# A change to a kernel

A Trainium2 kernel in raw Bass. Each change is traced through the code before it is run; then its result is given, and at the end why.

## The inputs

The reference program's inputs, by name, type and shape:

~~~text
L0_attn_u: float32 [2, 512, 256]
L0_attn_in_proj_kernel: float32 [256, 1288]
L0_attn_conv1d_weight: float32 [768, 4]
L0_attn_conv1d_bias: float32 [768]
L0_attn_dt_bias: float32 [8]
L0_attn_A_log: float32 [8]
L0_attn_D: float32 [8]
L0_attn_norm_weight: float32 [512]
L0_attn_out_proj_kernel: float32 [512, 256]
L0_ffn_in_gamma: float32 [256]
L0_ffn_in_beta: float32 [256]
L0_ffn_agg_w: float32 [256, 256]
L0_ffn_agg_b: float32 [256]
L0_ffn_pn_gamma: float32 [256]
L0_ffn_pn_beta: float32 [256]
L0_ffn_d1_w: float32 [256, 1024]
L0_ffn_d1_b: float32 [1024]
L0_ffn_d2_w: float32 [1024, 256]
L0_ffn_d2_b: float32 [256]
L0_ffn_bc_w: float32 [256, 256]
L0_ffn_bc_b: float32 [256]
L0_ffn_gate_w: float32 [256, 256]
L0_ffn_gate_b: float32 [256]
L0_ffn_out_gamma: float32 [256]
L0_ffn_out_beta: float32 [256]
~~~

## The kernel

This version passes the check below. Parts that the changes do not touch are left out, as marked.

~~~python
from contextlib import ExitStack
import concourse.bass as bass
from concourse import mybir
F32 = mybir.dt.float32
BF16 = mybir.dt.bfloat16
AX = mybir.AxisListType
ALU = mybir.AluOpType
ACT = mybir.ActivationFunctionType
P = 128
def macaron_program(nc: bass.Bass, a, out):
    NB, L, D = a["u"].shape
    KT = D // P
    NT = NB * L // P
    NC = L // P
    DI, CW = a["out_proj"].shape[0], a["conv_w"].shape[1]
    NH = a["D"].shape[0]
    HD = DI // NH
# ... lines 18 to 20 left out
    H = a["d1_w"].shape[1]
    HT = H // P
    STEPS = 4
    PAIRS = NT // 2
    LAST = [NC * (b + 1) - 1 for b in range(NB)]
    ORDER = LAST + [i for i in range(NT) if i not in LAST]
    EPS_LN, EPS_FFN = 1e-5, 1e-6
    with ExitStack() as ctx:
        def sb(name, shape, dt=F32):
            return ctx.enter_context(nc.sbuf_tensor(name, shape, dt))
        def sem(name):
            return ctx.enter_context(nc.semaphore(name))
# ... lines 33 to 36 left out
        bank = [x[:, :] for x in banks]
        x_sb = [sb(f"x{n}", [P, NT, D]) for n in range(3)]
        x_sb.append(x_sb[0])
        xn = sb("xn", [P, NT, D])
        xnT = sb("xnT", [P, KT, NT * P])
        ident = sb("ident", [P, P])
        ones = sb("ones", [P, P])
        avg = sb("avg", [P, P])
        tri = sb("tri", [P, P])
        after = sb("after", [P, P])
# ... lines 47 to 50 left out
        w_gate = sb("w_gate", [P, KT, D])
        w_agg = sb("w_agg", [P, KT, D])
        w_bc = sb("w_bc", [P, KT, D])
        w_d1 = sb("w_d1", [P, 3, KT, H], BF16)
        w_d2 = sb("w_d2", [P, 3, HT, D], BF16)
        conv_w = sb("conv_w", [P, CT, CW])
        row_gate_b = sb("row_gate_b", [1, D])
        gam = sb("gam", [P, D])
        bet = sb("bet", [P, D])
        head_par = sb("head_par", [P, 3, NH])
        ROWS = [("in_gamma", KT), ("in_beta", KT), ("agg_b", KT), ("pn_gamma", KT), ("pn_beta", KT),
                ("d2_b", KT), ("d1_b", HT), ("norm_w", XT), ("conv_b", CT), ("bc_b", KT)]
        row_at, n_rows = {}, 0
        for name, n in ROWS:
            row_at[name] = (n_rows, n)
            n_rows += n
        rows = sb("rows", [n_rows, P])
        cols = sb("cols", [P, n_rows])
        def col(name):
# ... lines 70 to 97 stand in the diff
        lastT = sb("lastT", [P, KT, NB])
        lastg = sb("lastg", [P, KT, NB])
        th = sb("th", [P, 2 * (STEPS + 1), KT, NB])
# ... lines 101 to 103 left out
        TC = NB + 2
# ... lines 105 to 107 left out
        hp = sb("hp", [P, HT, 3, NB], BF16)
        hrest = sb("hrest", [P, HT, NB])
# ... lines 110 to 124 left out
        hr = sb("hr", [P, HT, NB])
        hb = sb("hb", [P, HT, NB])
        hg = sb("hg", [P, HT, NB])
        c1 = sb("c1", [P, HT])
        cv = sb("cv", [P, 3, L])
        flat_cv = cv[:, :, :].rearrange("p t n -> p (t n)")
        uT = flat_cv[:, 0:2 * DI].rearrange("p (s t n) -> p s t n", s=2, n=P)
        usq = flat_cv[:, 2 * DI:3 * DI]
# ... lines 133 to 140 stand in the diff
        dte = sb("dte", [P, NT, NH])
        dtl = sb("dtl", [P, NT, NH])
        dt = sb("dt", [P, NT, NH])
# ... lines 144 to 151 left out
        R = sb("R", [P, 2, NH, P])
        E = sb("E", [P, 2, NH, P])
        M = E
# ... lines 155 to 161 left out
        S_first = x_sb[0][:, :, :].rearrange("p t n -> p (t n)").rearrange("p (s n) -> p s n", n=DI)
        yo = sb("yo", [P, 2, DI])
        Sd = yo
        yd = sb("yd", [P, 2, DI])
# ... lines 166 to 177 stand in the diff
        last_ps, last_mid, last_done, agg_ps, th_done, consts16 = map(
            sem, "last_ps last_mid last_done agg_ps th_done consts16".split())
        tg_done, t_hi, t_left, t_mid, t_lo, mean_ps, mu_done, dc_done, sq_done, var_ps, vs_done, rs_done = map(
            sem, "tg_done t_hi t_left t_mid t_lo mean_ps mu_done dc_done sq_done var_ps vs_done rs_done".split())
        gW_done, c1_done, mgW_done, h_ps, hs_done, hc_done, hr_done, hb_done, gelu_done, h_hi, h_left, h_mid, h_lo = map(
            sem, "gW_done c1_done mgW_done h_ps hs_done hc_done hr_done hb_done gelu_done h_hi h_left h_mid h_lo".split())
        d2_ps, thb_done, dsum_done, bcol_ps, bcol_done, b_hi, b_left, b_mid, b_lo, bdiag_done, bc_ps = map(
            sem, "d2_ps thb_done dsum_done bcol_ps bcol_done b_hi b_left b_mid b_lo bdiag_done bc_ps".split())
        ob_done, o_done, og_done, xb_done, x_done = map(sem, "ob_done o_done og_done xb_done x_done".split())
        dt_ps, dt_v, dt_n, dt_e, dt_l, dt_done, ea_done, dA_done, cs_ps, cs_done, rest_done, exps_done, wd_done = map(
            sem, "dt_ps dt_v dt_n dt_e dt_l dt_done ea_done dA_done cs_ps cs_done rest_done exps_done wd_done".split())
        proj_ps, tap0_done, conv_done, xc_done, z_ps, sz_done = map(
            sem, "proj_ps tap0_done conv_done xc_done z_ps sz_done".split())
        R_done, seg_ready, E_done, M_done, G_ps, GT_done, Bt_ps, Bt_done = map(
            sem, "R_done seg_ready E_done M_done G_ps GT_done Bt_ps Bt_done".split())
        xt_ps, xt_done, xdt_done, xw_done, xD_done, st_ps, Sd_done, S_done = map(
            sem, "xt_ps xt_done xdt_done xw_done xD_done st_ps Sd_done S_done".split())
        y_ps, yoff_ps, yo_done, yd_done, xo_done, u_done, ss_done, se_done, sr_done = map(
            sem, "y_ps yoff_ps yo_done yd_done xo_done u_done ss_done se_done sr_done".split())
        uT_ps, uT_done, out_ps, x2_done, stored = map(
            sem, "uT_ps uT_done out_ps x2_done stored".split())
# ... lines 199 to 201 left out
        def as_row(v):
            return v.rearrange("(o n) -> o n", o=1)
        def every_partition(v):
# ... lines 205 to 213 stand in the diff
        STATE_WITH = {CT + 2 + n: n for n in range(NC - 1)}
        Z_ORDER = ORDER
        def state(i):
            n = STATES.index(i)
            return S_first[:, n, :] if n < NT // 2 else S_more[:, n - NT // 2, :]
        def offs(p):
            return sum(i % NC > 0 for i in ORDER[:p])
        THOUGHT_AT = NB + 1
        STEP_AT = {THOUGHT_AT + 1 + s: s for s in range(STEPS)}
        @block.sync
# ... lines 224 to 234 stand in the diff
            sp.dma_start(w_out[:, :, :], a["out_proj"].rearrange("(t p) n -> p t n", p=P)).then_inc(ld_out, 16)
            for p, i in enumerate(ORDER):
                sp.wait_ge(x_done, NT + p + 1)
                sp.dma_start(out_tiles[:, i, :], x_sb[3][:, i, :]).then_inc(stored, 16)
            sp.wait_ge(stored, all_of(NT))
        @block.gpsimd
        def _(pool):
            for t, v in ((ident, 0.0), (ones, 1.0), (avg, 1.0 / D), (tri, 1.0), (after, 1.0), (mhalf, -0.5), (zero, 0.0)):
                pool.memset(t[:, :], v).then_inc(consts_zeroed, 1)
            pool.wait_ge(consts_zeroed, 7)
            pool.affine_select(out=ident[:, :], in_=ident[:, :], compare_op=ALU.not_equal, fill=1.0, base=0,
# ... lines 246 to 252 left out
            def ln_rstd(k):
                pool.wait_ge(ve_done, k + 1)
                n = slice(bn_before[k], bn_before[k + 1])
                inv_root(rstd[:, n], ve[:, n], len(LN_TILES[k])).then_inc(rstd_done, 1)
            def thought_rstd(n):
                pool.wait_ge(vs_done, n + 1)
                inv_root(rs[:, :], vs[:, :], NB).then_inc(rs_done, 1)
            def add_beta(x, part):
                pool.wait_ge(beta_ready, 1)
                pool.tensor_tensor(x[:, part, :], x[:, part, :],
                                   bet[:, :].unsqueeze(1).to_broadcast([P, part.stop - part.start, D]), ALU.add).then_inc(xb_done, 1)
            pool.wait_ge(consts_done, 3)
            pool.tensor_copy(identb[:, :], ident[:, :]).then_inc(consts16, 1)
            pool.tensor_copy(onesb[:, :], ones[:, :]).then_inc(consts16, 1)
# ... lines 267 to 281 stand in the diff
                pool.tensor_tensor(R[:, p % 2, :, :], dA[:, ORDER[p], :].unsqueeze(2).to_broadcast([P, NH, P]),
                                   tri[:, :].unsqueeze(1).to_broadcast([P, NH, P]), ALU.mult).then_inc(R_done, 1)
            def per_head(dst, src, w):
                return pool.tensor_tensor(dst.rearrange("p (h q) -> p h q", h=NH), src.rearrange("p (h q) -> p h q", h=NH),
                                          w.unsqueeze(2).to_broadcast([P, NH, HD]), ALU.mult)
            def x_dt(p):
                i = ORDER[p]
# ... lines 289 to 313 left out
            for p in range(NT):
# ... lines 315 to 318 left out
                if p in STEP_AT:
                    thought_rstd(STEPS + STEP_AT[p])
                if ORDER[p] % NC > 0:
                    pool.wait_ge(yo_done, offs(p) + 1)
                    pool.wait_ge(xD_done, p + 1)
                    pool.tensor_tensor(xD[:, p % 2, :], xD[:, p % 2, :], yo[:, p % 2, :], ALU.add).then_inc(xo_done, 1)
                if p + 1 < NT:
                    x_D(p + 1)
                if p >= 1:
                    ln_rstd(IN2[p - 1])
                    if p - 1 in LAST2:
                        ln_rstd(LAST2[p - 1])
# ... lines 331 to 347 stand in the diff
            act.dma_start(gam[:, :], every_partition(a["out_gamma"])).then_inc(ld_aff, 16)
            act.dma_start(bet[:, :], every_partition(a["out_beta"])).then_inc(ld_aff, 16)
# ... lines 350 to 386 stand in the diff
            act.activation(dte[:, :, :], dtn[:, :, :], ACT.Exp).then_inc(dt_e, 1)
            act.wait_ge(dt_e, 1)
            act.activation(dtl[:, :, :], dte[:, :, :], ACT.Ln, bias=ones[:, 0:1]).then_inc(dt_l, 1)
            act.wait_ge(ld_conv, 16)
            act.wait_ge(cols_ready, 1)
            def tap0(n):
# ... lines 393 to 396 left out
                act.activation(cv[:, n % 3, :], bank[(2, 3, 4)[n % 3]], ACT.Identity,
                               bias=col("conv_b")[:, ct:ct + 1], scale=conv_w[:, ct, CW - 1:CW]).then_inc(tap0_done, 1)
# ... lines 399 to 467 left out
                gate2(p)
        @block.tensor
        def _(pe):
# ... lines 471 to 498 stand in the diff
                for b in range(NB):
                    for t in range(KT):
                        last = pe.matmul(bank[5][:, t * NB + b:t * NB + b + 1], xnn[:, b, t * P:(t + 1) * P], ident[:, P - 1:P],
# ... lines 502 to 508 stand in the diff
                        last = pe.matmul(bank[5][:, 4 + m * NB:4 + (m + 1) * NB], w_agg[:, t, m * P:(m + 1) * P], lastg[:, t, :],
                                         start=(t == 0), stop=(t == KT - 1))
                last.then_inc(agg_ps, 1)
            def variance(n):
                pe.wait_ge(sq_done, n + 1)
                for t in range(KT):
                    last = pe.matmul(bank[5][:, 8:8 + NB], avg[:, :], sq[:, t, :], start=(t == 0), stop=(t == KT - 1))
                last.then_inc(var_ps, 1)
            def up(f, s):
                n, at = STEPS * f + s, (STEPS + 1) * f + s
                pe.wait_ge(th_done, at + 1)
                for t in range(KT):
                    last = pe.matmul(bank[5][:, 8:8 + NB], avg[:, :], th[:, at, t, :], start=(t == 0), stop=(t == KT - 1))
# ... lines 522 to 528 stand in the diff
                    if f == 0 and m == HT // 2:
                        variance(n)
                    for c in range(3):
                        for t in range(KT):
                            moving = tp[:, t, :, 0:(TC if n == 0 else NB)]
                            last = pe.matmul(bank[4][:, m * 3 * TC:m * 3 * TC + width], w_d1[:, c, t, m * P:(m + 1) * P], moving,
                                             start=(c == 0 and t == 0), stop=(c == 2 and t == KT - 1))
                last.then_inc(h_ps, 1)
            def down(f, s):
# ... lines 538 to 544 stand in the diff
                            last = pe.matmul(bank[5][:, 16 + m * 3 * NB:16 + (m + 1) * 3 * NB], w_d2[:, c, t, m * P:(m + 1) * P],
                                             hp[:, t, :, :].rearrange("p c b -> p (c b)"),
                                             start=(c == 0 and t == 0), stop=(c == 2 and t == HT - 1))
                last.then_inc(d2_ps, 1)
            def spread_columns(f):
                pe.wait_ge(ld_bc, 16)
                at = (STEPS + 1) * f + STEPS
                pe.wait_ge(th_done, at + 1)
                for m in range(KT):
                    for t in range(KT):
                        last = pe.matmul(bank[5][:, 4 + m * NB:4 + (m + 1) * NB], w_bc[:, t, m * P:(m + 1) * P], th[:, at, t, :],
                                         start=(t == 0), stop=(t == KT - 1))
                last.then_inc(bcol_ps, 1)
            def spread_rows(f):
                pe.wait_ge(bdiag_done, 3 * (f + 1))
                for b in range(NB):
                    for t in range(KT):
                        for c in range(3):
                            last = pe.matmul(bank[4][:, b * D + t * P:b * D + (t + 1) * P], onesb[:, :], bdiag[:, c, t * NB + b, :],
                                             start=(c == 0), stop=(c == 2))
                last.then_inc(bc_ps, 1)
            thought_in(0)
            thought_agg(0)
# ... lines 568 to 584 stand in the diff
            for i in range(NT):
                for t in range(KT):
                    last = pe.matmul(bank[5][:, i * NH:(i + 1) * NH], xnT[:, t, i * P:(i + 1) * P], w_in[:, t, base:base + NH],
                                     start=(t == 0), stop=(t == KT - 1))
            last.then_inc(dt_ps, 1)
# ... lines 590 to 596 stand in the diff
                for t in range(KT):
                    last = pe.matmul(bank[(2, 3, 4)[n % 3]], w_in[:, t, DI + ct * P:DI + (ct + 1) * P], xnT[:, t, b * L:(b + 1) * L],
                                     start=(t == 0), stop=(t == KT - 1))
                last.then_inc(proj_ps, 1)
            def gate_z(n):
# ... lines 602 to 604 left out
                for t in range(KT):
                    last = pe.matmul(bank[6], xnT[:, t, i * P:(i + 1) * P], w_in[:, t, 0:DI],
                                     start=(t == 0), stop=(t == KT - 1))
                last.then_inc(z_ps, 1)
# ... lines 609 to 613 left out
            def turn_x(i):
# ... lines 615 to 617 left out
                for t in range(XT):
                    last = pe.transpose(bank[i % 2][:, t * P:(t + 1) * P], xc[:, t, i * P:(i + 1) * P], ident[:, :])
# ... lines 620 to 649 left out
            def segments(p):
# ... lines 651 to 653 left out
                for j in range(2):
                    last = pe.matmul(bank[2 + j], after[:, :], R[:, p % 2, :, :].rearrange("p h l -> p (h l)")[:, j * 512:(j + 1) * 512],
# ... lines 656 to 677 left out
            def within_chunk(p):
# ... lines 679 to 684 left out
                for h in range(NH):
                    last = pe.matmul(bank[6][:, h * HD:(h + 1) * HD], M[:, p % 2, h, :], xdt[:, p % 2, h * HD:(h + 1) * HD],
                                     start=True, stop=True)
                last.then_inc(y_ps, 1)
            def turn_u(p):
# ... lines 690 to 694 left out
                for t in range(XT):
                    last = pe.transpose(bank[0][:, t * P:(t + 1) * P], yd[:, p % 2, t * P:(t + 1) * P], ident[:, :])
                last.then_inc(uT_ps, 1)
            def project_out(p):
# ... lines 699 to 702 left out
                else:
                    pe.wait_ge(sg2_done, p - 1)
                for t in range(XT):
                    last = pe.matmul(bank[1][:, 0:D], uT[:, p % 2, t, :], w_out[:, t, :],
                                     start=(t == 0), stop=(t == XT - 1))
# ... lines 708 to 714 stand in the diff
                last.then_inc(xnT2_ps, 1)
            def gate2(p):
                tok = slice(ORDER[p] * P, (ORDER[p] + 1) * P)
# ... lines 718 to 720 left out
                else:
                    pe.wait_ge(sg2_done, p)
                for t in range(KT):
                    pe.matmul(bank[1][:, 0:D], xnT[:, t, tok], w_gate[:, t, :], start=(t == 0), stop=False)
                pe.matmul(bank[1][:, 0:D], ones[0:1, :], row_gate_b[:, :], start=False, stop=True).then_inc(gate2_ps, 1)
# ... lines 726 to 760 left out
        def _(dve):
            def ln_stats(k, src, wait):
                tiles = LN_TILES[k]
                at = bn_before[k]
                for n, i in enumerate(tiles):
                    wait(i)
                    dve.bn_stats(bn[:, at + n, :], src(n, i)).then_inc(bn_done, 1)
                for n, i in enumerate(tiles):
                    dve.wait_ge(bn_done, at + n + 1)
                    dve.bn_aggr(mv[:, at + n, :], bn[:, at + n, :]).then_inc(ag_done, 1)
                dve.wait_ge(ag_done, bn_before[k + 1])
                dve.tensor_scalar(ve[:, at:bn_before[k + 1]], mv[:, at:bn_before[k + 1], 1], LN_EPS[k], None, ALU.add).then_inc(ve_done, 1)
# ... lines 773 to 790 stand in the diff
                dve.wait_ge(cols_ready, 1)
                at, _ = row_at["pn_gamma"]
                both = cols[:, at:at + 2 * KT].rearrange("p (c t) -> p t c", c=2)
                dve.tensor_copy(tp[:, :, 0, NB:TC], both).then_inc(gb_parts, 1)
                dve.wait_ge(gb_parts, 1)
                dve.tensor_tensor(gb_rest[:, :, :], both, tp[:, :, 0, NB:TC], ALU.subtract).then_inc(gb_parts, 1)
# ... lines 797 to 799 left out
                dve.tensor_tensor(tp[:, :, 2, NB:TC], gb_rest[:, :, :], tp[:, :, 1, NB:TC], ALU.subtract).then_inc(gb_parts, 2)
# ... lines 801 to 806 left out
            def thought_first(f):
                dve.wait_ge(agg_ps, f + 1)
                at = (STEPS + 1) * f
                dve.tensor_tensor(th[:, at, :, :], bank[5][:, 4:4 + KT * NB].rearrange("p (t b) -> p t b", t=KT), wide(col("agg_b")),
                                  ALU.add).then_inc(th_done, 1)
            def step_parts(f, s):
                n, at = STEPS * f + s, (STEPS + 1) * f + s
# ... lines 814 to 826 left out
            def step_mean(f, s):
                n, at = STEPS * f + s, (STEPS + 1) * f + s
# ... lines 829 to 878 left out
            def step_end(f, s):
                n, at = STEPS * f + s, (STEPS + 1) * f + s
# ... lines 881 to 886 left out
            def vector_parts(f):
# ... lines 888 to 895 left out
                dve.tensor_tensor(brest[:, :, :], bcol[:, :, :], bp[:, 0, :, :], ALU.subtract).then_inc(b_left, 1)
# ... lines 897 to 899 left out
                dve.tensor_tensor(bp[:, 2, :, :], brest[:, :, :], bp[:, 1, :, :], ALU.subtract).then_inc(b_lo, 1)
            def vector_diagonals(f):
                dve.wait_ge(b_lo, f + 1)
                dve.wait_ge(consts16, 2)
                for c in range(3):
# ... lines 905 to 912 stand in the diff
            def out_centred(k):
# ... lines 914 to 979 stand in the diff
            dve.tensor_tensor(dtv[:, :, :], bank[5][:, 0:N64].rearrange("p (t h) -> p t h", t=NT), by_tile(head_par[:, 0, :]),
                              ALU.add).then_inc(dt_v, 1)
            dve.wait_ge(dt_v, 1)
            flat = lambda v: v[:, :, :].rearrange("p t h -> p (t h)")
            dve.scalar_tensor_tensor(out=flat(dtn), in0=flat(dtv), scalar=-1.0, in1=flat(dtv), op0=ALU.mult, op1=ALU.min).then_inc(dt_n, 1)
            dve.wait_ge(dt_l, 1)
            dve.scalar_tensor_tensor(out=flat(dt), in0=flat(dtv), scalar=0.0, in1=flat(dtl), op0=ALU.max, op1=ALU.add).then_inc(dt_done, 1)
            dve.wait_ge(dt_done, 1)
            dve.wait_ge(ea_done, 1)
            dve.scalar_tensor_tensor(out=dA[:, :, :], in0=dt[:, :, :], scalar=-1.0, in1=by_tile(ea[:, :]), op0=ALU.mult,
                                     op1=ALU.mult).then_inc(dA_done, 1)
            heads = lambda v: v.rearrange("p (h q) -> p h q", h=NH)
            def convolve(n):
                b, ct = divmod(n, CT)
                dve.wait_ge(tap0_done, n + 1)
                for k in range(1, CW):
                    dst = cv[:, n % 3, k:L]
# ... lines 997 to 1040 left out
            def masked(p):
# ... lines 1042 to 1044 left out
                dve.tensor_tensor(GT[:, p % 2, :], bank[1][:, 0:P], tri[:, :], ALU.mult).then_inc(GT_done, 1)
            def weights(p):
                dve.wait_ge(E_done, p + 1)
                dve.wait_ge(GT_done, p + 1)
                dve.tensor_tensor(M[:, p % 2, :, :], E[:, p % 2, :, :], GT[:, p % 2, :].unsqueeze(1).to_broadcast([P, NH, P]), ALU.mult)\
                   .then_inc(M_done, 1)
            def residual(p):
                i = ORDER[p]
                dve.wait_ge(out_ps, p + 1)
                dve.wait_ge(sr_done, p + 1)
                dve.scalar_tensor_tensor(out=x_sb[2][:, i, :], in0=bank[1][:, 0:D], scalar=sr[:, i:i + 1],
                                         in1=x_sb[1][:, i, :], op0=ALU.mult, op1=ALU.add).then_inc(x2_done, 1)
# ... lines 1057 to 1070 stand in the diff
                    dve.tensor_tensor(o[:, i, :], o[:, i, :], xn[:, i, :], ALU.add).then_inc(o_done, 1)
            masked(0)
            weights(0)
            for p in range(NT):
                i, j = ORDER[p], p % 2
# ... lines 1076 to 1131 left out
            ln_stats(OUT2, tiles_of(o), lambda i: dve.wait_ge(o_done, PAIRS + ORDER.index(i) + 1))
            out_centred(OUT2)
            gated_2(range(NT // 2, NT))
# ... lines 1135 to 1141 stand in the diff
    "out_proj": "L0_attn_out_proj_kernel", "in_gamma": "L0_ffn_in_gamma", "in_beta": "L0_ffn_in_beta", "agg_w": "L0_ffn_agg_w",
    "agg_b": "L0_ffn_agg_b", "pn_gamma": "L0_ffn_pn_gamma", "pn_beta": "L0_ffn_pn_beta", "d1_w": "L0_ffn_d1_w",
    "d1_b": "L0_ffn_d1_b", "d2_w": "L0_ffn_d2_w", "d2_b": "L0_ffn_d2_b", "bc_w": "L0_ffn_bc_w", "bc_b": "L0_ffn_bc_b",
# ... lines 1145 to 1162 left out
~~~

## The check

Each version is built for the chip and then run in the instruction-level simulator with its race detector on. The run must end, and the outputs must be finite and agree with the reference within bounds. A version can fail by a data race, a semaphore race, a deadlock, NaN or inf, wrong values, a read of memory that it has not written, or a refusal by the build. The simulator fills memory that was never written with NaN and refuses most reads of bytes that still belong to an earlier tile. The race detector takes semaphore waits and drains, with what follows from them, as order. Queue order serves between TensorE's matmuls and transposes, except in the row-tile case below; on another engine it does not order a compute instruction's write after an earlier compute instruction's read, whatever the distance. It also counts as data races, when nothing orders them, two engines on one PSUM bank and 32-partition quadrant, reads included; two matmuls from different row tiles of one tiling mode into one bank and quadrant; and two Pool instructions in which different Q7 cores both read or both write the same 16 partitions, the cores being counted from each operand's start partition. A wait on an engine's compute instruction covers its earlier compute instructions. Most reads of SBUF or PSUM bytes last written under another tensor's name are refused, padding included.

## Change 1, to the kernel above

~~~diff
--- before.py
+++ after.py
@@ -70,28 +70,29 @@
             at, n = row_at[name]
             return cols[:, at:at + n]
         OTHERS = [i for i in range(NT) if i not in LAST]
-        HALF = [list(range(NT // 2)), list(range(NT // 2, NT))]
-        LN = [("in", 0, LAST, EPS_LN), ("last", 0, LAST, EPS_FFN), ("in", 1, OTHERS, EPS_LN),
-              ("out", 0, HALF[0], EPS_FFN), ("out", 0, HALF[1], EPS_FFN),
-              ("mamba", 0, HALF[0], EPS_LN),
-              ("mamba", 1, HALF[1], EPS_LN)]
+        PAIR = [[2 * g, 2 * g + 1] for g in range(PAIRS)]
+        LN = [("in", LAST, EPS_LN), ("last", LAST, EPS_FFN), ("in", OTHERS, EPS_LN)]
+        OUT1, MAMBA = {}, {}
+        for kind, g in (("out", 0), ("out", 1), ("mamba", 0), ("out", 2), ("mamba", 1), ("out", 3), ("mamba", 2), ("mamba", 3)):
+            (OUT1 if kind == "out" else MAMBA)[g] = len(LN)
+            LN.append((kind, PAIR[g], EPS_FFN if kind == "out" else EPS_LN))
         IN2, LAST2 = {}, {}
         for p, i in enumerate(ORDER):
             IN2[p] = len(LN)
-            LN.append(("in", 1, [i], EPS_LN))
+            LN.append(("in", [i], EPS_LN))
             if i in LAST:
                 LAST2[p] = len(LN)
-                LN.append(("last", 1, [i], EPS_FFN))
+                LN.append(("last", [i], EPS_FFN))
         OUT2 = len(LN)
-        LN += [("out", 1, ORDER[:NT // 2], EPS_FFN), ("out", 1, ORDER[NT // 2:], EPS_FFN)]
-        LN_TILES = [g[2] for g in LN]
-        LN_EPS = [g[3] for g in LN]
-        MAMBA_LN = 5
+        LN += [("out", ORDER[:NT // 2], EPS_FFN), ("out", ORDER[NT // 2:], EPS_FFN)]
+        LN_TILES = [g[1] for g in LN]
+        LN_EPS = [g[2] for g in LN]
         bn_before = [sum(len(t) for t in LN_TILES[:k]) for k in range(len(LN_TILES) + 1)]
         bn = sb("bn", [P, bn_before[-1], 6])
         mv = sb("mv", [P, bn_before[-1], 2])
         ve = sb("ve", [P, bn_before[-1]])
         rstd = sb("rstd", [P, bn_before[-1]])
+        nb = sb("nb", [P, NT])
         xnn = sb("xnn", [P, NB, D])
         sz = sb("sz", [P, NT, DI])
         sg, o = sz[:, :, 0:D], sz[:, :, D:2 * D]
@@ -133,8 +134,11 @@
         bdiag = sb("bdiag", [P, 3, KT * NB, P], BF16)
         xc = sb("xc", [P, CT, NB * L])
         flat_xc = xc[:, :, :].rearrange("p t n -> p (t n)")
-        raw = [flat_xc[:, 0:KT * H], flat_xc[:, KT * H:2 * KT * H]]
-        left = flat_xc[:, 2 * KT * H:3 * KT * H]
+        raw = [flat_xc[:, q * KT * H // 2:(q + 1) * KT * H // 2] for q in range(4)]
+        def part(q, c):
+            w = (w_d1, w_d2)[q // 2][:, c, :, :].rearrange("p t n -> p (t n)")
+            n = KT * H // 2
+            return w[:, q % 2 * n:(q % 2 + 1) * n]
         N64 = NT * NH
         dtv = sb("dtv", [P, NT, NH])
         dtn = sb("dtn", [P, NT, NH])
@@ -166,12 +170,12 @@
         ss = sb("ss", [P, NT])
         se = sb("se", [P, NT])
         sr = sb("sr", [P, NT])
-        ld_x, ld_x2, ld_rows, ld_chain, ld_d1, ld_d2, ld_gate, ld_bc, ld_aff, ld_head, ld_in, ld_conv, ld_out = map(
-            sem, "ld_x ld_x2 ld_rows ld_chain ld_d1 ld_d2 ld_gate ld_bc ld_aff ld_head ld_in ld_conv ld_out".split())
+        ld_x, ld_x2, ld_rows, ld_agg, ld_d, ld_gate, ld_bc, ld_aff, ld_head, ld_in, ld_conv, ld_out = map(
+            sem, "ld_x ld_x2 ld_rows ld_agg ld_d ld_gate ld_bc ld_aff ld_head ld_in ld_conv ld_out".split())
         consts_zeroed, consts_done, rows_T, cols_ready, gamma_ready, beta_ready, out_scaled = map(
             sem, "consts_zeroed consts_done rows_T cols_ready gamma_ready beta_ready out_scaled".split())
-        bn_done, ag_done, ve_done, rstd_done, xn_done, xnn_done = map(
-            sem, "bn_done ag_done ve_done rstd_done xn_done xnn_done".split())
+        bn_done, ag_done, ve_done, rstd_done, nb_done, xn_last, xn_others, xn_mamba, xn2_done, xnn_done = map(
+            sem, "bn_done ag_done ve_done rstd_done nb_done xn_last xn_others xn_mamba xn2_done xnn_done".split())
         xnT_ps, xnT_done, gate_ps, sg_done = map(sem, "xnT_ps xnT_done gate_ps sg_done".split())
         xnT2_ps, xnT2_done, gate2_ps, sg2_done = map(sem, "xnT2_ps xnT2_done gate2_ps sg2_done".split())
         w_hi, w_left, w_mid, w_lo, gb_parts, gb_left = map(sem, "w_hi w_left w_mid w_lo gb_parts gb_left".split())
@@ -205,9 +209,6 @@
             return as_row(v).to_broadcast([P, v.shape[0]])
         def all_of(n):
             return 16 * n
-        XN_ORDER = LAST + OTHERS, list(range(NT)), ORDER
-        def xn_ready(r, i):
-            return NT * r + XN_ORDER[r].index(i) + 1
         STATES = [i for i in range(NT) if i % NC < NC - 1]
         Z_WITH = {1 + n: n for n in range(NT - 2)}
         TURN_WITH = {CT + 1 + i: i for i in range(NC)}
@@ -224,11 +225,17 @@
         def _(sp):
             for i in LAST:
                 sp.dma_start(x_sb[0][:, i, :], x_tiles[:, i, :]).then_inc(ld_x, 16)
-            sp.dma_start(raw[0].rearrange("p (t n) -> p t n", t=KT), a["d1_w"].rearrange("(t p) n -> p t n", p=P)).then_inc(ld_d1, 16)
-            sp.dma_start(w_agg[:, :, :], a["agg_w"].rearrange("(t p) n -> p t n", p=P)).then_inc(ld_chain, 16)
-            sp.dma_start(raw[1].rearrange("p (t n) -> p t n", t=HT), a["d2_w"].rearrange("(t p) n -> p t n", p=P)).then_inc(ld_d2, 16)
+            for name, n in ROWS[0::2]:
+                at, _ = row_at[name]
+                sp.dma_start(rows[at:at + n, :], a[name].rearrange("(t p) -> t p", p=P)).then_inc(ld_rows, 16)
+            sp.dma_start(w_agg[:, :, :], a["agg_w"].rearrange("(t p) n -> p t n", p=P)).then_inc(ld_agg, 16)
+            for t in range(KT):
+                sp.dma_start(raw[t], a["d1_w"][t * P:(t + 1) * P, :]).then_inc(ld_d, 16)
             for b in range(NB):
                 sp.dma_start(x_sb[0][:, NC * b:LAST[b], :], x_tiles[:, NC * b:LAST[b], :]).then_inc(ld_x2, 16)
+            for h in range(2):
+                rows_of = a["d2_w"][h * H // 2:(h + 1) * H // 2, :]
+                sp.dma_start(raw[2 + h].rearrange("p (t n) -> p t n", n=D), rows_of.rearrange("(t p) n -> p t n", p=P)).then_inc(ld_d, 16)
             sp.dma_start(w_gate[:, :, :], a["gate_w"].rearrange("(t p) n -> p t n", p=P)).then_inc(ld_gate, 16)
             sp.dma_start(w_bc[:, :, :], a["bc_w"].rearrange("(t p) n -> p t n", p=P)).then_inc(ld_bc, 16)
             sp.dma_start(w_in[:, :, :], a["in_proj"].rearrange("(t p) n -> p t n", p=P)).then_inc(ld_in, 16)
@@ -267,15 +274,33 @@
             ln_rstd(0)
             ln_rstd(1)
             for s in range(STEPS):
+                thought_rstd(s)
+                if s == 0:
+                    ln_rstd(2)
+                    at = bn_before[2]
+                    for n, i in enumerate(OTHERS):
+                        pool.tensor_scalar(xn[:, i, :], x_sb[0][:, i, :], mv[:, at + n, 0:1], rstd[:, at + n:at + n + 1],
+                                           ALU.subtract, ALU.mult).then_inc(xn_others, 1)
                 if s == 1:
-                    ln_rstd(2)
-                thought_rstd(s)
-                if s == 2:
-                    pool.wait_ge(xn_done, NT)
-                    for h in HALF:
-                        add_beta(x_sb[0], slice(h[0], h[-1] + 1))
-            for k in range(3, MAMBA_LN + 2):
-                ln_rstd(k)
+                    pool.wait_ge(xn_others, len(OTHERS))
+                    for g in range(PAIRS):
+                        add_beta(x_sb[0], slice(2 * g, 2 * g + 2))
+            def add_xn(g):
+                pair = slice(2 * g, 2 * g + 2)
+                pool.wait_ge(ob_done, 2 * g + 2)
+                pool.tensor_tensor(o[:, pair, :], o[:, pair, :], xn[:, pair, :], ALU.add).then_inc(o_done, 1)
+            add_xn(0)
+            add_xn(1)
+            ln_rstd(OUT1[0])
+            add_xn(2)
+            ln_rstd(OUT1[1])
+            ln_rstd(MAMBA[0])
+            add_xn(3)
+            ln_rstd(OUT1[2])
+            ln_rstd(MAMBA[1])
+            ln_rstd(OUT1[3])
+            ln_rstd(MAMBA[2])
+            ln_rstd(MAMBA[3])
             def seg_moving(p):
                 if p >= 2:
                     pool.wait_ge(seg_ready, p - 1)
@@ -331,17 +356,17 @@
                 pool.wait_ge(se_done, p + 1)
                 inv_root(sr[:, ORDER[p]:ORDER[p] + 1], se[:, ORDER[p]:ORDER[p] + 1], 1).then_inc(sr_done, 1)
                 if p >= 4:
-                    pool.wait_ge(xn_done, 2 * NT + p - 3)
+                    pool.wait_ge(xn2_done, p - 3)
                     add_beta(x_sb[2], slice(ORDER[p - 4], ORDER[p - 4] + 1))
             ln_rstd(IN2[NT - 1])
             for p in range(NT - 4, NT):
-                pool.wait_ge(xn_done, 2 * NT + p + 1)
+                pool.wait_ge(xn2_done, p + 1)
                 add_beta(x_sb[2], slice(ORDER[p], ORDER[p] + 1))
             ln_rstd(OUT2)
             ln_rstd(OUT2 + 1)
         @block.scalar
         def _(act):
-            for name, n in ROWS:
+            for name, n in ROWS[1::2]:
                 at, _ = row_at[name]
                 act.dma_start(rows[at:at + n, :], a[name].rearrange("(t p) -> t p", p=P)).then_inc(ld_rows, 16)
             act.dma_start(row_gate_b[:, :], as_row(a["gate_b"])).then_inc(ld_gate, 16)
@@ -350,37 +375,45 @@
             for n, name in enumerate(("dt_bias", "A_log", "D")):
                 act.dma_start(head_par[:, n, :], every_partition(a[name])).then_inc(ld_head, 16)
             act.dma_start(conv_w[:, :, :], a["conv_w"].rearrange("(t p) k -> p t k", p=P)).then_inc(ld_conv, 16)
-            def turn(r, pairs):
-                for g in pairs:
-                    n = PAIRS * r + g
-                    act.wait_ge(xnT_ps, n + 1)
-                    act.activation(xnT[:, :, 2 * P * g:2 * P * (g + 1)], bank[n % 2].rearrange("p (t n) -> p t n", t=KT),
-                                   ACT.Copy).then_inc(xnT_done, 1)
-            def gate(f, g):
-                act.wait_ge(gate_ps, PAIRS * f + g + 1)
-                act.activation(sg[:, 2 * g:2 * g + 2, :], bank[(2, 3, 6, 7)[g]].rearrange("p (t n) -> p t n", t=2),
-                               ACT.Tanh, scale=0.5).then_inc(sg_done, 1)
-            def split(n, ld, parts):
-                act.wait_ge(ld, 16)
-                act.activation(parts(0), raw[n], ACT.Copy).then_inc(w_hi, 1)
-                act.wait_ge(w_left, n + 1)
-                act.activation(parts(1), left, ACT.Copy).then_inc(w_mid, 1)
+            def turn(r, g):
+                n = PAIRS * r + g
+                act.wait_ge(xnT_ps, n + 1)
+                act.activation(xnT[:, :, 2 * P * g:2 * P * (g + 1)], bank[n % 2].rearrange("p (t n) -> p t n", t=KT),
+                               ACT.Copy).then_inc(xnT_done, 1)
+            def gate(i):
+                act.wait_ge(gate_ps, i + 1)
+                act.activation(sg[:, i, :], bank[(2, 3, 6, 7)[i % 4]][:, 0:D], ACT.Tanh, scale=0.5).then_inc(sg_done, 1)
             def gelu(n):
                 act.wait_ge(hb_done, n + 1)
                 act.activation(hg[:, :, :], hb[:, :, :], ACT.Gelu).then_inc(gelu_done, 1)
-            split(0, ld_d1, lambda c: w_d1[:, c, :, :].rearrange("p t n -> p (t n)"))
-            split(1, ld_d2, lambda c: w_d2[:, c, :, :].rearrange("p t n -> p (t n)"))
+            for n in range(2):
+                for q in (2 * n, 2 * n + 1):
+                    act.wait_ge(ld_d, all_of(q + 1))
+                    act.activation(part(q, 0), raw[q], ACT.Copy).then_inc(w_hi, 1)
+                for q in (2 * n, 2 * n + 1):
+                    act.wait_ge(w_left, q + 1)
+                    act.activation(part(q, 1), raw[q], ACT.Copy).then_inc(w_mid, 1)
             for s in range(STEPS):
                 gelu(s)
                 if s == 1:
-                    turn(0, range(PAIRS))
-                if s == 2:
-                    gate(0, 0)
-                if s == 3:
-                    gate(0, 1)
-                    gate(0, 2)
-            gate(0, 3)
-            turn(1, range(PAIRS))
+                    for g in range(PAIRS):
+                        turn(0, g)
+                if s >= 2:
+                    gate(s - 2)
+            for i in range(2, NT):
+                gate(i)
+            def normalise_pair(g):
+                at = bn_before[MAMBA[g]]
+                act.wait_ge(o_done, g + 1)
+                for n, i in enumerate(PAIR[g]):
+                    act.wait_ge(nb_done, g + 1)
+                    act.activation(xn[:, i, :], x_sb[1][:, i, :], ACT.Identity, bias=nb[:, i:i + 1], scale=rstd[:, at + n:at + n + 1])\
+                       .then_inc(xn_mamba, 1)
+            normalise_pair(0)
+            for g in range(1, PAIRS):
+                normalise_pair(g)
+                turn(1, g - 1)
+            turn(1, PAIRS - 1)
             act.wait_ge(ld_head, all_of(3))
             act.activation(ea[:, :], head_par[:, 1, :], ACT.Exp).then_inc(ea_done, 1)
             act.wait_ge(dt_n, 1)
@@ -471,28 +504,30 @@
             pe.wait_ge(consts_done, 3)
             pe.wait_ge(ld_rows, all_of(len(ROWS)))
             pe.transpose(bank[5][:, 0:n_rows], rows[:, :], ident[0:n_rows, 0:n_rows]).then_inc(rows_T, 1)
-            def turn(r, pairs):
-                for g in pairs:
-                    n = PAIRS * r + g
-                    if n >= 2:
-                        pe.wait_ge(xnT_done, n - 1)
-                    for i in (2 * g, 2 * g + 1):
-                        pe.wait_ge(xn_done, xn_ready(r, i))
-                        for t in range(KT):
-                            last = pe.transpose(bank[n % 2][:, t * 2 * P + (i % 2) * P:t * 2 * P + (i % 2 + 1) * P],
-                                                xn[:, i, t * P:(t + 1) * P], ident[:, :])
-                    last.then_inc(xnT_ps, 1)
-            def gates(f, g):
-                if g == 0:
+            def turn(r, g):
+                n = PAIRS * r + g
+                if n >= 2:
+                    pe.wait_ge(xnT_done, n - 1)
+                if r == 1:
+                    pe.wait_ge(xn_mamba, 2 * g + 2)
+                else:
+                    pe.wait_ge(xn_last, NB)
+                    pe.wait_ge(xn_others, len(OTHERS))
+                for i in PAIR[g]:
+                    for t in range(KT):
+                        last = pe.transpose(bank[n % 2][:, t * 2 * P + (i % 2) * P:t * 2 * P + (i % 2 + 1) * P],
+                                            xn[:, i, t * P:(t + 1) * P], ident[:, :])
+                last.then_inc(xnT_ps, 1)
+            def gate(i):
+                if i == 0:
                     pe.wait_ge(ld_gate, all_of(2))
-                pe.wait_ge(xnT_done, PAIRS * 2 * f + g + 1)
-                dst = bank[(2, 3, 6, 7)[g]]
-                for i in (2 * g, 2 * g + 1):
-                    half = dst[:, (i % 2) * D:(i % 2 + 1) * D]
-                    for t in range(KT):
-                        pe.matmul(half, xnT[:, t, i * P:(i + 1) * P], w_gate[:, t, :], start=(t == 0), stop=False)
-                    last = pe.matmul(half, ones[0:1, :], row_gate_b[:, :], start=False, stop=True)
-                last.then_inc(gate_ps, 1)
+                if i >= 4:
+                    pe.wait_ge(sg_done, i - 3)
+                pe.wait_ge(xnT_done, i // 2 + 1)
+                dst = bank[(2, 3, 6, 7)[i % 4]][:, 0:D]
+                for t in range(KT):
+                    pe.matmul(dst, xnT[:, t, i * P:(i + 1) * P], w_gate[:, t, :], start=(t == 0), stop=False)
+                pe.matmul(dst, ones[0:1, :], row_gate_b[:, :], start=False, stop=True).then_inc(gate_ps, 1)
             def thought_in(f):
                 pe.wait_ge(xnn_done, NB * (f + 1))
                 pe.wait_ge(cols_ready, 1)
@@ -502,7 +537,7 @@
                                          start=True, stop=True)
                 last.then_inc(last_ps, 1)
             def thought_agg(f):
-                pe.wait_ge(ld_chain, 16)
+                pe.wait_ge(ld_agg, 16)
                 pe.wait_ge(last_done, f + 1)
                 for m in range(KT):
                     for t in range(KT):
@@ -522,7 +557,7 @@
                 last.then_inc(mean_ps, 1)
                 pe.wait_ge(t_lo, n + 1)
                 if n == 0:
-                    pe.wait_ge(w_lo, 1)
+                    pe.wait_ge(w_lo, 2)
                     pe.wait_ge(gb_parts, 5)
                 width = 3 * TC if n == 0 else 3 * NB
                 for m in range(HT):
@@ -538,7 +573,7 @@
                 n = STEPS * f + s
                 pe.wait_ge(h_lo, n + 1)
                 if n == 0:
-                    pe.wait_ge(w_lo, 2)
+                    pe.wait_ge(w_lo, 4)
                 for m in range(KT):
                     for c in range(3):
                         for t in range(HT):
@@ -568,17 +603,22 @@
             for s in range(STEPS):
                 up(0, s)
                 if s == 1:
-                    turn(0, range(0, 2))
-                elif s >= 2:
-                    gates(0, 2 * s - 4)
+                    turn(0, 0)
+                    turn(0, 1)
+                if s >= 2:
+                    gate(s - 2)
                 down(0, s)
                 if s == 1:
-                    turn(0, range(2, PAIRS))
-                elif s >= 2:
-                    gates(0, 2 * s - 3)
+                    turn(0, 2)
+                    turn(0, 3)
             spread_columns(0)
+            gate(2)
+            gate(3)
             spread_rows(0)
-            turn(1, range(PAIRS))
+            for i in range(4, NT):
+                gate(i)
+            for g in range(PAIRS):
+                turn(1, g)
             pe.wait_ge(ld_in, 16)
             pe.wait_ge(xnT_done, 2 * PAIRS)
             base = DI + CD
@@ -590,7 +630,7 @@
             def project(n):
                 b, ct = divmod(n, CT)
                 if n < 3:
-                    pe.wait_ge(sg_done, PAIRS)
+                    pe.wait_ge(sg_done, NT)
                     pe.wait_ge(ob_done, NT)
                 else:
                     pe.wait_ge(conv_done, (CW - 1) * (n - 2))
@@ -708,7 +748,7 @@
                 last.then_inc(out_ps, 1)
             def turn_xn2(p):
                 i = ORDER[p]
-                pe.wait_ge(xn_done, 2 * NT + p + 1)
+                pe.wait_ge(xn2_done, p + 1)
                 pe.wait_ge(uT_done, min(p + 2, NT))
                 for t in range(KT):
                     last = pe.transpose(bank[0][:, t * P:(t + 1) * P], xn[:, i, t * P:(t + 1) * P], ident[:, :])
@@ -773,18 +813,17 @@
             def normalise(k, n, src, dst):
                 at = bn_before[k] + n
                 return dve.tensor_scalar(dst, src, mv[:, at, 0:1], rstd[:, at:at + 1], ALU.subtract, ALU.mult)
-            def normalise_group(k, src, dst):
+            def normalise_group(k, x, done):
                 dve.wait_ge(rstd_done, k + 1)
                 for n, i in enumerate(LN_TILES[k]):
-                    normalise(k, n, src[:, i, :], dst[:, i, :]).then_inc(xn_done, 1)
+                    normalise(k, n, x[:, i, :], xn[:, i, :]).then_inc(done, 1)
             wide = lambda v: v.unsqueeze(2).to_broadcast([P, v.shape[1], NB])
-            def left_over(n, parts):
-                dve.wait_ge(w_hi, n + 1)
-                if n > 0:
-                    dve.wait_ge(w_lo, n)
-                dve.tensor_tensor(left, raw[n], parts(0), ALU.subtract).then_inc(w_left, 1)
-                dve.wait_ge(w_mid, n + 1)
-                dve.tensor_tensor(parts(2), left, parts(1), ALU.subtract).then_inc(w_lo, 1)
+            def without_high(q):
+                dve.wait_ge(w_hi, q + 1)
+                dve.tensor_tensor(raw[q], raw[q], part(q, 0), ALU.subtract).then_inc(w_left, 1)
+            def low(q):
+                dve.wait_ge(w_mid, q + 1)
+                dve.tensor_tensor(part(q, 2), raw[q], part(q, 1), ALU.subtract).then_inc(w_lo, 1)
             def columns():
                 dve.wait_ge(rows_T, 1)
                 dve.tensor_copy(cols[:, :], bank[5][:, 0:n_rows]).then_inc(cols_ready, 1)
@@ -905,8 +944,7 @@
                     dve.tensor_tensor(bdiag[:, c, :, :], identb[:, :].unsqueeze(1).to_broadcast([P, KT * NB, P]),
                                       bp[:, c, :, :].rearrange("p t b -> p (t b)").unsqueeze(2).to_broadcast([P, KT * NB, P]),
                                       ALU.mult).then_inc(bdiag_done, 1)
-            def gated(f, i, read):
-                read()
+            def gated(i):
                 b = i // NC
                 dve.scalar_tensor_tensor(out=o[:, i, :], in0=sg[:, i, :], scalar=1.0, in1=bank[4][:, b * D:(b + 1) * D],
                                          op0=ALU.add, op1=ALU.mult).then_inc(ob_done, 1)
@@ -914,66 +952,87 @@
                 for n, i in enumerate(LN_TILES[k]):
                     dve.scalar_tensor_tensor(out=o[:, i, :], in0=o[:, i, :], scalar=mv[:, bn_before[k] + n, 0:1], in1=gam[:, :],
                                              op0=ALU.subtract, op1=ALU.mult).then_inc(og_done, 1)
-            def out_added(f, h, k):
+            def out_added(f, before, k):
                 dve.wait_ge(rstd_done, k + 1)
                 for n, i in enumerate(LN_TILES[k]):
-                    dve.wait_ge(og_done, NT * f + h * NT // 2 + n + 1)
-                    dve.wait_ge(xb_done, h + 1 if f == 0 else 2 + h * NT // 2 + n + 1)
+                    dve.wait_ge(og_done, NT * f + before + n + 1)
+                    dve.wait_ge(xb_done, before // 2 + 1 if f == 0 else PAIRS + before + n + 1)
                     at = bn_before[k] + n
                     dve.scalar_tensor_tensor(out=x_sb[2 * f + 1][:, i, :], in0=o[:, i, :], scalar=rstd[:, at:at + 1],
                                              in1=x_sb[2 * f][:, i, :], op0=ALU.mult, op1=ALU.add).then_inc(x_done, 1)
             tiles_of = lambda t: lambda n, i: t[:, i, :]
-            parts_1 = lambda c: w_d1[:, c, :, :].rearrange("p t n -> p (t n)")
-            parts_2 = lambda c: w_d2[:, c, :, :].rearrange("p t n -> p (t n)")
             x = x_sb[0]
             ln_stats(0, tiles_of(x), lambda i: dve.wait_ge(ld_x, all_of(NB)))
-            normalise_group(0, x, xn)
-            ln_stats(1, tiles_of(xn), lambda i: dve.wait_ge(xn_done, xn_ready(0, i)))
+            normalise_group(0, x, xn_last)
+            ln_stats(1, tiles_of(xn), lambda i: dve.wait_ge(xn_last, LAST.index(i) + 1))
             dve.wait_ge(rstd_done, 2)
             for b in range(NB):
                 normalise(1, b, xn[:, LAST[b], :], xnn[:, b, :]).then_inc(xnn_done, 1)
             columns()
-            left_over(0, parts_1)
+            without_high(0)
+            without_high(1)
             thought_start(0)
+            low(0)
+            low(1)
             thought_first(0)
             for s in range(STEPS):
                 step_parts(0, s)
                 step_mean(0, s)
+                if s == 0:
+                    without_high(2)
                 step_variance(s)
                 if s == 0:
-                    left_over(1, parts_2)
-                    ln_stats(2, tiles_of(x), lambda i: dve.wait_ge(ld_x2, all_of(NB)))
+                    without_high(3)
                 if s == 1:
-                    normalise_group(2, x, xn)
-                if s == 2:
                     dve.wait_ge(ld_aff, all_of(2))
                     dve.tensor_scalar(bet[:, :], bet[:, :], 0.5, None, ALU.mult).then_inc(beta_ready, 1)
                     dve.tensor_scalar(gam[:, :], gam[:, :], 0.5, None, ALU.mult).then_inc(gamma_ready, 1)
                 step_hidden(s)
+                if s == 0:
+                    low(2)
                 step_gelu(s)
+                if s == 0:
+                    low(3)
+                    ln_stats(2, tiles_of(x), lambda i: dve.wait_ge(ld_x2, all_of(NB)))
                 step_end(0, s)
             vector_parts(0)
             vector_diagonals(0)
             dve.wait_ge(bc_ps, 1)
-            for i in range(NT):
-                gated(0, i, lambda: dve.wait_ge(sg_done, i // 2 + 1))
-            for g in range(PAIRS):
-                pair = slice(2 * g, 2 * g + 2)
-                dve.wait_ge(ob_done, 2 * g + 2)
-                dve.tensor_tensor(o[:, pair, :], o[:, pair, :], xn[:, pair, :], ALU.add).then_inc(o_done, 1)
-            for h in range(2):
-                ln_stats(3 + h, tiles_of(o), lambda i: dve.wait_ge(o_done, i // 2 + 1))
+            def gated_pair(g):
+                for i in PAIR[g]:
+                    dve.wait_ge(sg_done, i + 1)
+                    gated(i)
+            def out_stats(g):
+                ln_stats(OUT1[g], tiles_of(o), lambda i: dve.wait_ge(o_done, g + 1))
+            def out_pair(g):
+                out_added(0, 2 * g, OUT1[g])
+                ln_stats(MAMBA[g], tiles_of(x_sb[1]), lambda i: dve.wait_ge(x_done, i + 1))
+            def mamba_bias(g):
+                at = bn_before[MAMBA[g]]
+                dve.wait_ge(rstd_done, MAMBA[g] + 1)
+                dve.scalar_tensor_tensor(out=nb[:, 2 * g:2 * g + 2], in0=mv[:, at:at + 2, 0], scalar=-1.0, in1=rstd[:, at:at + 2],
+                                         op0=ALU.mult, op1=ALU.mult).then_inc(nb_done, 1)
             dve.wait_ge(gamma_ready, 1)
-            for h in range(2):
-                out_centred(3 + h)
-            for h in range(2):
-                out_added(0, h, 3 + h)
-            for h in range(2):
-                ln_stats(MAMBA_LN + h, tiles_of(x_sb[1]), lambda i: dve.wait_ge(x_done, i + 1))
-                if h == 0:
-                    dve.wait_ge(xnT_ps, PAIRS)
-            for h in range(2):
-                normalise_group(MAMBA_LN + h, x_sb[1], xn)
+            gated_pair(0)
+            gated_pair(1)
+            out_stats(0)
+            gated_pair(2)
+            out_centred(OUT1[0])
+            out_stats(1)
+            out_pair(0)
+            gated_pair(3)
+            out_centred(OUT1[1])
+            out_stats(2)
+            out_pair(1)
+            mamba_bias(0)
+            out_centred(OUT1[2])
+            out_stats(3)
+            out_pair(2)
+            mamba_bias(1)
+            out_centred(OUT1[3])
+            out_pair(3)
+            mamba_bias(2)
+            mamba_bias(3)
             by_tile = lambda v: v.unsqueeze(1).to_broadcast([P, NT, NH])
             dve.wait_ge(ld_head, all_of(3))
             dve.wait_ge(dt_ps, 1)
@@ -1057,14 +1116,15 @@
                 ln_stats(IN2[p], tiles_of(x_sb[2]), lambda i: dve.wait_ge(x2_done, p + 1))
             def next_xn(p):
                 i = ORDER[p]
-                normalise_group(IN2[p], x_sb[2], xn)
+                normalise_group(IN2[p], x_sb[2], xn2_done)
                 if p in LAST2:
-                    ln_stats(LAST2[p], tiles_of(xn), lambda i: dve.wait_ge(xn_done, 2 * NT + p + 1))
+                    ln_stats(LAST2[p], tiles_of(xn), lambda i: dve.wait_ge(xn2_done, p + 1))
                     dve.wait_ge(rstd_done, LAST2[p] + 1)
                     normalise(LAST2[p], 0, xn[:, i, :], xnn[:, p, :]).then_inc(xnn_done, 1)
             def gated_2(ps):
                 for p in ps:
-                    gated(1, ORDER[p], lambda: dve.wait_ge(sg2_done, p + 1))
+                    dve.wait_ge(sg2_done, p + 1)
+                    gated(ORDER[p])
                 for p in ps:
                     i = ORDER[p]
                     dve.wait_ge(ob_done, NT + p + 1)
@@ -1135,7 +1195,7 @@
             out_added(1, 0, OUT2)
             ln_stats(OUT2 + 1, tiles_of(o), lambda i: dve.wait_ge(o_done, PAIRS + ORDER.index(i) + 1))
             out_centred(OUT2 + 1)
-            out_added(1, 1, OUT2 + 1)
+            out_added(1, NT // 2, OUT2 + 1)
 _SHORT = {
     "u": "L0_attn_u", "in_proj": "L0_attn_in_proj_kernel", "conv_w": "L0_attn_conv1d_weight", "conv_b": "L0_attn_conv1d_bias",
     "dt_bias": "L0_attn_dt_bias", "A_log": "L0_attn_A_log", "D": "L0_attn_D", "norm_w": "L0_attn_norm_weight",
~~~

### Trace

1. Hunks in order.
 - LN tables: groups become LAST, LAST, OTHERS, then out0, out1, mamba0, out2, mamba1, out3, mamba2, mamba3. `nb` [P, NT] is new.
 - `raw` becomes four quarters inside `xc`, `left` goes, and `part(q, c)` views `w_d1`/`w_d2`.
 - Semaphores: `ld_d1`, `ld_d2` and `ld_chain` become `ld_d` and `ld_agg`. `xn_done` becomes `xn_last`, `xn_others`, `xn_mamba`, `xn2_done`; `nb_done` is new.
 - Sync: half of the rows, plus four `ld_d` loads.
 - Pool: normalises OTHERS, adds `xn` into `o`, new `ln_rstd` order.
 - Scalar: other half of the rows, weight split per quarter, gate per tile, mamba normalisation.
 - TensorE: gates per tile on banks 2, 3, 6, 7; turns on banks 0 and 1; `w_lo` waits 2 and 4.
 - Vector: `without_high`, `low`, pairwise output stage, `mamba_bias`.

2. Rows. `ROWS[0::2]` on Sync and `ROWS[1::2]` on Scalar give 5 + 5 increments of 16 to `ld_rows`. TensorE waits `all_of(len(ROWS))` = 160, the full total, so the order of completion is irrelevant. `ld_agg` has one load and a wait of 16.

3. `ld_d`. Sync issues `raw[0]` and `raw[1]` with `.then_inc(ld_d, 16)`, then the `ld_x2` loads, then `raw[2]` and `raw[3]`, with no wait on that queue. Scalar runs `act.wait_ge(ld_d, all_of(q + 1))`: 16 for q=0, 32 for q=1, 48 for q=2, 64 for q=3. Is 16 proof that `raw[0]` landed? The Trainium skill, on DMA, says each engine posts its own +1, that completion is not FIFO per issuing engine, and that two DMAs in flight on one semaphore can let a wait of 16·(k+1) pass before DMA k has landed. Eight increments of load 0 plus eight of load 1 make 16. Only the wait for 64 covers everything.

4. Does another line close it? Scalar's first read, `act.activation(part(q, 0), raw[q], ACT.Copy)`, follows that wait directly. Nothing holds Sync back until Scalar has passed 16. The removed code had `ld_d1` and `ld_d2`, one load each. The other printed multi-load waits ask for the total: `ld_rows` all_of(len(ROWS)), `ld_x` all_of(NB), `ld_x2` all_of(NB), `ld_gate` all_of(2), `ld_head` all_of(3), `ld_aff` all_of(2). The waits at 16, 32 and 48 can therefore be met by increments of different loads. This stays open.

5. In-place split. Scalar reads `raw[q]` and raises `w_hi`; Vector waits q+1, overwrites `raw[q]` and raises `w_left`; Scalar waits q+1 and writes part 1; Vector waits `w_mid` q+1 and writes part 2. For q=0 and q=3 each value is 1 and 4. TensorE needs `w_lo` 2 for `w_d1` and 4 for `w_d2`. These chains are ordered. Each quarter holds KT·H/2 columns, H when KT is 2, which matches a row block of `d1_w`.

6. Pool, s=0. `ln_rstd(2)` ends in `inv_root(...).then_inc(rstd_done, 1)`, which writes `rstd`. The next Pool instructions are `pool.tensor_scalar(xn[:, i, :], ..., rstd[:, at + n:at + n + 1], ...)`. Is there `pool.wait_ge(rstd_done, 3)`? None is printed between them. `mv` is covered by the `ve_done` wait inside `ln_rstd`, and `x_sb[0]` follows through Vector's `ld_x2` wait. The `rstd` read rests on queue order alone. The Trainium skill says completion of a Pool instruction does not hold back the next; its stale-read case is across cores, while here each core reads its own partitions. The detector, however, takes waits and drains as order, with queue order named only for TensorE. This is a second open place, a probable read-after-write race.

7. Later accesses of `xn` and `x_sb[0]`. `pool.wait_ge(xn_others, len(OTHERS))` precedes `add_beta`, so those reads are finished. Vector's reads of the LAST tiles precede its `ve_done` for group 2. TensorE's turn waits for both `xn_last` and `xn_others`. Scalar rewrites `xn` after `o_done` g+1 (Pool has read the pair) and after its own round-0 turns waited on `xnT_ps` through 4. Closed.

8. Output stage counts. Pool: add 0, add 1, rstd out0, add 2, rstd out1, rstd mamba0, add 3, rstd out2, and so on. Vector: gated 0, gated 1, out_stats 0, gated 2, centred 0, out_stats 1, out_pair 0, gated 3. Add 1 needs `ob_done` 4, available. Out_pair 0 needs `rstd_done` 4, and Pool reaches it after add 1. Add 3 needs `ob_done` 8, behind out_pair 0, whose needs Pool has already met. The last, mamba_bias 3, waits for 11, the last Pool rstd of this stage. The `bn` order matches LN: 3, 4, 5, 6, 7, 8, 9, 10. No cycle here.

9. Additions. `out_added` in round 0 waits `xb_done` g+1 of 4. In round 1 it waits PAIRS + before + n + 1, from 5 to 12, matching four pair adds plus eight single ones. `og_done` is before + n + 1, 1 to 8 in round 0. `o_done` is 4 after round 0 and then PAIRS + position. These agree.

10. Gates. At i=4, TensorE waits `sg_done` 1 and reuses bank 2; at i=7 it waits 4 and reuses bank 7. Scalar handles gates 0 and 1 at s=2 and s=3, then 2 to 7. `project` waits `sg_done` NT. Round-1 turns on Scalar come after all eight `gate_ps` waits, so the gate reads of `xnT` are finished.

11. Mamba normalisation: `nb` = −mean·rstd, so scale·x + bias gives (x − mean)·rstd. Vector waits for `rstd_done` before `nb`, and Scalar's `nb_done` g+1 carries that order to `rstd` and `x_sb[1]`. TensorE waits `xn_mamba` 2g+2. Correct. Nothing here touches an unwritten byte, and only a small tensor and about three semaphores are added.

12. Weighing. Two places stay open. The `ld_d` waits are among Scalar's earliest and are intermediate values on a semaphore with several DMAs in flight, so different increments can meet them. The Pool read of `rstd` without a wait comes later and would be a data race. Arithmetic and step order hold. The first failure forecast is the semaphore race on `ld_d`, with the data race as the alternative if the detector orders loads of one queue.

Verdict before the run: it fails with a semaphore race (chance of passing: 12 in 100).

### Result

The version failed with a semaphore race.

~~~text
SemaphoreRace: Activation (I-339) waits for semaphore $104 ld_d >= 16, which can be met by SP (I-60) (incremented it to 16) and also by SP (I-65) (incremented it to 64): on hardware the wait may pass after either.
~~~

## Trying a fix

Steps 3 and 4 found it: Activation (I-339) waits for ld_d >= 16, and SP (I-60), which raises it to 16, and SP (I-65), which raises it to 64, can both supply counts. Each quarter needs its own semaphore; thresholds 32 and 48 share the slip. The unwaited `rstd` read of step 6 is mended as well.

~~~diff
--- before.py
+++ after.py
@@ -171,6 +171,7 @@
         se = sb("se", [P, NT])
         sr = sb("sr", [P, NT])
-        ld_x, ld_x2, ld_rows, ld_agg, ld_d, ld_gate, ld_bc, ld_aff, ld_head, ld_in, ld_conv, ld_out = map(
-            sem, "ld_x ld_x2 ld_rows ld_agg ld_d ld_gate ld_bc ld_aff ld_head ld_in ld_conv ld_out".split())
+        ld_x, ld_x2, ld_rows, ld_agg, ld_gate, ld_bc, ld_aff, ld_head, ld_in, ld_conv, ld_out = map(
+            sem, "ld_x ld_x2 ld_rows ld_agg ld_gate ld_bc ld_aff ld_head ld_in ld_conv ld_out".split())
+        ld_d = [sem(f"ld_d{q}") for q in range(4)]
         consts_zeroed, consts_done, rows_T, cols_ready, gamma_ready, beta_ready, out_scaled = map(
             sem, "consts_zeroed consts_done rows_T cols_ready gamma_ready beta_ready out_scaled".split())
@@ -231,10 +232,10 @@
             sp.dma_start(w_agg[:, :, :], a["agg_w"].rearrange("(t p) n -> p t n", p=P)).then_inc(ld_agg, 16)
             for t in range(KT):
-                sp.dma_start(raw[t], a["d1_w"][t * P:(t + 1) * P, :]).then_inc(ld_d, 16)
+                sp.dma_start(raw[t], a["d1_w"][t * P:(t + 1) * P, :]).then_inc(ld_d[t], 16)
             for b in range(NB):
                 sp.dma_start(x_sb[0][:, NC * b:LAST[b], :], x_tiles[:, NC * b:LAST[b], :]).then_inc(ld_x2, 16)
             for h in range(2):
                 rows_of = a["d2_w"][h * H // 2:(h + 1) * H // 2, :]
-                sp.dma_start(raw[2 + h].rearrange("p (t n) -> p t n", n=D), rows_of.rearrange("(t p) n -> p t n", p=P)).then_inc(ld_d, 16)
+                sp.dma_start(raw[2 + h].rearrange("p (t n) -> p t n", n=D), rows_of.rearrange("(t p) n -> p t n", p=P)).then_inc(ld_d[2 + h], 16)
             sp.dma_start(w_gate[:, :, :], a["gate_w"].rearrange("(t p) n -> p t n", p=P)).then_inc(ld_gate, 16)
             sp.dma_start(w_bc[:, :, :], a["bc_w"].rearrange("(t p) n -> p t n", p=P)).then_inc(ld_bc, 16)
@@ -279,4 +280,5 @@
                     ln_rstd(2)
                     at = bn_before[2]
+                    pool.wait_ge(rstd_done, 3)
                     for n, i in enumerate(OTHERS):
                         pool.tensor_scalar(xn[:, i, :], x_sb[0][:, i, :], mv[:, at + n, 0:1], rstd[:, at + n:at + n + 1],
@@ -389,5 +391,5 @@
             for n in range(2):
                 for q in (2 * n, 2 * n + 1):
-                    act.wait_ge(ld_d, all_of(q + 1))
+                    act.wait_ge(ld_d[q], 16)
                     act.activation(part(q, 0), raw[q], ACT.Copy).then_inc(w_hi, 1)
                 for q in (2 * n, 2 * n + 1):
~~~

Each `ld_d[q]` receives one load's 16, so its wait has only one source. `pool.wait_ge(rstd_done, 3)` follows exactly three `ln_rstd` calls and cannot block by itself. Three semaphores are added; the printed ones leave room, and KT of 2 keeps indices at 0 to 3. The pairwise output stage and left-out lines have not yet run to the end and could hide another fault, but the printed orders close, so passing is more likely. Chance of passing: 77 in 100.

The patched version passed the check.

The pass confirms that one semaphore per quarter cures the race on `ld_d`; the loads still start without waiting for each other, and nothing of the change is given up. The added `pool.wait_ge(rstd_done, 3)` was not tested alone, so neither its need nor the suspicion of step 6 is proven. No other printed wait shows the slip. The patched version was not run on a chip.

## Why change 1 failed

The deciding rule is from the Trainium skill's DMA page: a load's increment arrives as +1 from engines that finish independently, so only a full total that no other load in flight can feed proves arrival. Before the change `ld_d1` and `ld_d2` each had one load and a wait of 16. A chip can be harmed too: Scalar could copy bytes of `raw[0]` that have not arrived. The page reports stale partitions measured on trn2 in that pattern; this kernel on a chip was not run.

The trace in hindsight. The forecast was right; steps 3 and 4 decided it. Recounting `ld_rows` (160), `w_lo` (2 and 4), `xb_done` (5 to 12 in round 1) and the last `rstd_done` value of the stage (11) agrees with the code. Step 6's second suspicion, the Pool read of `rstd` with no wait, was never reported. The patched version adds the wait together with the cure of `ld_d`, so whether the read alone would fail was not run. Steps 7 and 8 lean partly on bodies left out, such as `inv_root`; the pass of the patched version found no fault there.

To carry over. When one load is cut into several that share a semaphore, check for every wait that each load it does not count is ordered after the wait, or after the increments that the wait counts. Where a later load may already be in flight, wait for the total that includes it, hold that load back, or give each load its own semaphore.
